# A change to a kernel

A Trainium2 kernel in raw Bass for eight cores. Each change is traced through the code before it is run; then its result is given, and at the end why.

## The inputs

From the reference program:

~~~python
kernel_name = 'mk_seq_postln_d1_jaxref_1024_66a343'
def setup_inputs(seed: int = 0):
    np.random.seed(seed)
    _w = jnp.asarray
    def _L0_attn_setup():
        import jax, jax.numpy as jnp
        import numpy as np
        B, N, D, H, BS = (4, 4096, 1024, 16, 64)
        key = jax.random.key(seed)
        ks = jax.random.split(key, 5)
        s = 0.02
        w = lambda k: jax.random.normal(k, (D, D), dtype=jnp.float32) * s
        return {'x': jax.random.normal(ks[0], (B, N, D), dtype=jnp.float32), 'Wq': w(ks[1]), 'bq': jnp.zeros((D,), jnp.float32), 'Wk': w(ks[2]), 'bk': jnp.zeros((D,), jnp.float32), 'Wv': w(ks[3]), 'bv': jnp.zeros((D,), jnp.float32), 'Wo': w(ks[4]), 'bo': jnp.zeros((D,), jnp.float32), 'global_indices': jnp.array([0, N // BS - 1], dtype=jnp.int32)}
    _L0_attn_in = _L0_attn_setup()
    def _L0_ffn_setup():
        import jax, jax.numpy as jnp
        import numpy as np
        B, S, D, H, E, K = (4, 2048, 1024, 4096, 4, 2)
        key = jax.random.key(seed)
        ks = jax.random.split(key, 7)
        s1 = 1.0 / np.sqrt(D)
        s2 = 1.0 / np.sqrt(H)
        return {'x': jax.random.normal(ks[0], (B, S, D), jnp.float32), 'w1': jax.random.uniform(ks[1], (E, D, H), jnp.float32, -s1, s1), 'b1': jax.random.uniform(ks[2], (E, H), jnp.float32, -s1, s1), 'w2': jax.random.uniform(ks[3], (E, H, D), jnp.float32, -s2, s2), 'b2': jax.random.uniform(ks[4], (E, D), jnp.float32, -s2, s2), 'wr': jax.random.uniform(ks[5], (D, E), jnp.float32, -s1, s1), 'br': jax.random.uniform(ks[6], (E,), jnp.float32, -s1, s1)}
    _L0_ffn_in = _L0_ffn_setup()
    _d = {
        "L0_attn_x": _L0_attn_in["x"],
        "L0_attn_Wq": _L0_attn_in["Wq"],
        "L0_attn_bq": _L0_attn_in["bq"],
        "L0_attn_Wk": _L0_attn_in["Wk"],
        "L0_attn_bk": _L0_attn_in["bk"],
        "L0_attn_Wv": _L0_attn_in["Wv"],
        "L0_attn_bv": _L0_attn_in["bv"],
        "L0_attn_Wo": _L0_attn_in["Wo"],
        "L0_attn_bo": _L0_attn_in["bo"],
        "L0_attn_global_indices": _L0_attn_in["global_indices"],
        "L0_ffn_w1": _L0_ffn_in["w1"],
        "L0_ffn_b1": _L0_ffn_in["b1"],
        "L0_ffn_w2": _L0_ffn_in["w2"],
        "L0_ffn_b2": _L0_ffn_in["b2"],
        "L0_ffn_wr": _L0_ffn_in["wr"],
        "L0_ffn_br": _L0_ffn_in["br"],
    }
    _x0 = _d["L0_attn_x"]
    _d["L0_attn_x"] = jax.random.normal(jax.random.fold_in(jax.random.key(seed), 1), (16, 2048, 1024), dtype=_x0.dtype)
    del _x0
    return _d
~~~

## The kernel

This version passes the check below. Parts that the changes do not touch are left out, as marked.

~~~python
from contextlib import ExitStack
import numpy as np
import concourse.bass as bass
import concourse.mybir as mybir
from concourse.bass_utils import run_bass_kernel_spmd
F32 = mybir.dt.float32
BF16 = mybir.dt.bfloat16
U32 = mybir.dt.uint32
AF = mybir.ActivationFunctionType
ALU = mybir.AluOpType
AX = mybir.AxisListType
N_CORES = 8
B_CORE = 2
SEQ = 2048
D = 1024
# ... lines 16 to 19 left out
E = 4
HID = 4096
TOK = B_CORE * SEQ
NPR = 8
NCH = SEQ // 128
NBLK = TOK // 128
TILE = 512
# ... lines 27 to 29 left out
NQ = [4 if o == "F" else 2 for o in ORDER]
QC = [sum(NQ[:j]) for j in range(NT + 1)]
# ... lines 32 to 45 stand in the diff
    "w1_ld0", "w1_ld1", "w1_ld2", "w1_ld3", "w1_ld4", "w1_ld5", "w1_ld6", "w1_ld7",
    "w2_ld0", "w2_ld1", "w2_ld2", "w2_ld3", "w2_ld4", "w2_ld5", "w2_ld6", "w2_ld7",
# ... lines 48 to 52 left out
def build_program(g_gather, g_keep):
    NK = len(g_keep)
    nc = bass.Bass("TRN2", target_bir_lowering=False)
    def hbm(name, shape, dt, kind="Internal"):
        return nc.dram_tensor(name, shape, dt, kind=kind).ap()
    IN = "ExternalInput"
    x_h = hbm("x", [TOK, D], F32, IN)
    xT_h = hbm("xT", [B_CORE, 4, 128, 8 * 512], F32, IN)
    wqk_h = hbm("wqk", [NPR, 128, 2 * D], F32, IN)
    wv_h = hbm("wv", [128, 8 * D], F32, IN)
    wo_h = hbm("wo", [128, 8 * D], F32, IN)
    bqk_h = hbm("bqk", [128, 16], F32, IN)
# ... lines 65 to 70 stand in the diff
    w2_h = hbm("w2", [8, E * 128, 4096], F32, IN)
    b2_h = hbm("b2", [E, D], F32, IN)
    y_h = hbm("y", [TOK, D], F32, "ExternalOutput")
    w1s = [hbm(f"w1s{k}", [E * 128, 4096], BF16) for k in range(8)]
    w2s = [hbm(f"w2s{k}", [E * 128, 4096], BF16) for k in range(8)]
    xs = hbm("xs", [TOK + TRASH, D], BF16)
    acc = [hbm(f"acc{i}", [TOK + TRASH, 512], F32) for i in range(2)]
    vt = hbm("vt", [VT * TILE, 2], U32)
    vt8 = vt.rearrange("(r q) w -> r (q w)", q=4)
    vt4 = vt.rearrange("(r q) w -> r (q w)", q=2)
    es = ExitStack()
    S = {n: es.enter_context(nc.semaphore(n)) for n in SEMS}
    def sb(es_, name, shape, dtype):
        return es_.enter_context(nc.sbuf_tensor(name, shape, dtype))
    def psum(name, shape, dtype):
        return es.enter_context(nc.psum_tensor(name, shape, dtype))
    ident = sb(es, "ident", [128, 128], BF16)
    ltri = sb(es, "ltri", [128, 128], BF16)
    ones_bf = sb(es, "ones_bf", [128, 128], BF16)
    ones32 = sb(es, "ones32", [128, 128], F32)
    epsc = sb(es, "epsc", [128, 1], F32)
    br_b = sb(es, "br_b", [128, E], F32)
    wts4 = sb(es, "wts4", [128, E], F32)
    ebase = sb(es, "ebase", [128, E], F32)
    k512 = sb(es, "k512", [128, 8], F32)
    iotu = sb(es, "iotu", [128, NT], F32)
    bse = sb(es, "bse", [128, 16], F32)
    iotp = sb(es, "iotp", [128, 1], F32)
# ... lines 99 to 104 stand in the diff
    mcar = sb(es, "mcar", [128, E], F32)
    mcar_bf = sb(es, "mcar_bf", [128, E], BF16)
    rtt = [sb(es, f"rtt{i}", [128, 8 * E], F32) for i in range(6)]
    rts = [sb(es, f"rts{i}", [128, 8], F32) for i in range(8)]
    vidx = sb(es, "vidx", [128, NT], U32)
    widx = sb(es, "widx", [128, NT], U32)
    dum = sb(es, "dum", [1, 1], F32)
    tab = sb(es, "tab", [128, 2 * QC[NT]], U32)
    es_a = ExitStack()
    wv = sb(es_a, "wv_sb", [128, 8 * D], BF16)
# ... lines 115 to 119 left out
    wo = sb(es_a, "wo_sb", [128, 8 * D], BF16)
    ctx = sb(es_a, "ctx", [128, NCH * D], BF16)
# ... lines 122 to 127 left out
    bq8 = sb(es_a, "bq8", [128, 8], F32)
# ... lines 129 to 133 left out
    ctxT = [sb(es_a, f"ctxT{i}", [128, D], BF16) for i in range(2)]
    xr = [sb(es_a, f"xr{i}", [128, D], F32) for i in range(3)]
    xb16 = [sb(es_a, f"xb16_{i}", [128, D], BF16) for i in range(2)]
    junk = sb(es_a, "junk", [128, D], BF16)
    with ExitStack() as e1:
        P = [sb(e1, f"P{i}", [128, 640], BF16) for i in range(3)]
        PT = [sb(e1, f"PT{i}", [128, 640], BF16) for i in range(2)]
# ... lines 141 to 149 stand in the diff
    bo_p = [ctx[:, 4 * D:5 * D], ctx[:, 5 * D:6 * D], ctx[:, 6 * D:7 * D]]
    junkF = junk.bitcast(F32)
    es_f = ExitStack()
# ... lines 153 to 173 left out
    psV = psum("psV", [128, 512], F32)
# ... lines 175 to 180 stand in the diff
        return [q2 for q2 in range(n2) if max(0, 2 * NQ[j] - 1 - n2 + q2) == at]
# ... lines 182 to 185 left out
    POS = {}
    nbank = [0, 0]
    def put(key, bank):
        POS[key] = (bank, nbank[bank])
# ... lines 190 to 243 left out
        return (0, 64) if keep[0] % 2 == 0 else (64, 128)
# ... lines 245 to 250 stand in the diff
        sp.dma_start(vt.rearrange("(t p q) w -> p t (q w)", p=128, q=4),
                     vinit.rearrange("p (t k) -> p t k", k=8)).then_inc(S["init_st"], 16)
        sp.dma_start(xs[TOK:TOK + TRASH, :].rearrange("(q p) d -> p q d", p=128),
                     zrow[:, :].unsqueeze(1).broadcast_to([128, 4, D])).then_inc(S["init_st"], 16)
        for i in range(2):
# ... lines 256 to 291 stand in the diff
                     b1_h.rearrange("(e p) k -> p e k", p=128)).then_inc(S["b1a_ld"], 16)
        for i in range(32):
            e, k = i // 8, i % 8
            if i:
                sp.wait_ge(S["csm"], 8 * i)
            if i == 0:
                sp.wait_ge(S["cast0"], 16 * 16)
# ... lines 299 to 316 left out
    def run_gpsimd(gp):
# ... lines 318 to 356 left out
        gp.affine_select(out=ident[:, :], in_=ident[:, :], compare_op=ALU.not_equal, fill=1.0,
                         base=0, pattern=[[-1, 128]], channel_multiplier=1)
        gp.affine_select(out=ltri[:, :], in_=ones_bf[:, :], compare_op=ALU.is_gt, fill=0.0,
                         base=0, pattern=[[1, 128]], channel_multiplier=-1).then_inc(S["const"], 1)
        jobs = [(w, s, k, e) for e in range(E) for k in range(8)
                for w, s in ((w1_h, w1s), (w2_h, w2s))]
        def cast(i):
            src, dst, k, e = jobs[i]
# ... lines 365 to 370 stand in the diff
                n = NPR * b + pr
# ... lines 372 to 374 left out
                if pr == NPR - 1 and b + 1 < B_CORE:
# ... lines 376 to 396 stand in the diff
        def load_rows(j):
# ... lines 398 to 405 left out
        def load_b1(j):
            if j:
                gp.wait_ge(S["h_act"], 32 * (j - 1) + 1)
            gp.indirect_dma_start(b1g[j % 2][:, :], None, b1_h,
                                  bass.IndirectOffsetOnAxis(ap=widx[:, j:j + 1], axis=0)).then_inc(S["b1_ld"], 16)
        def load_w(dst, srcs, sem, k, j):
            gp.indirect_dma_start(dst[:, 4096 * k:4096 * k + 4096], None, srcs[k],
                                  bass.IndirectOffsetOnAxis(ap=widx[:, j:j + 1], axis=0)).then_inc(S[f"{sem}{k}"], 16)
# ... lines 414 to 423 stand in the diff
        gp.wait_ge(S["vt_st"], 16 * 64)
# ... lines 425 to 463 left out
    def run_tensor(pe):
# ... lines 465 to 470 left out
        def kq_half(n, tt, which, half):
# ... lines 472 to 478 left out
            for dc in range(4 * half, 4 * half + 4):
                mm = pe.matmul(psP[bank][:, :], kq_col(n, which, dc),
                               xT[:, 4096 * tt + 512 * dc:4096 * tt + 512 * dc + 512], start=dc == 0, stop=dc == 7)
            if half:
                mm.then_inc(S[f"pp_ps{bank}"], 1)
        def kq_tile(n, tt, which):
            kq_half(n, tt, which, 0)
# ... lines 486 to 491 stand in the diff
                               wv[:, D * dc + 512 * half:D * dc + 512 * half + 512], start=dc == 0, stop=dc == 7)
            mm.then_inc(S[f"pp_ps{bank}"], 1)
        def scores(n, c):
            G = 16 * n + c
            if c == 0:
                bank, m = POS[("k", n, 3)]
                pe.wait_ge(S[f"pp_ev{bank}"], m + 1)
# ... lines 499 to 523 left out
        def turn(n, c):
            G = 16 * n + c
# ... lines 526 to 530 left out
            for u in range(2):
# ... lines 532 to 538 left out
                mm = pe.matmul(psT[:, o + 192:o + 320], p[:, 192:320], ident[:, :], start=True, stop=True,
                               is_transpose=True)
            mm.then_inc(S["t_ps"], 1)
        def values(n, c):
            G = 16 * n + c
            pe.wait_ge(S["pt_ev"], G + 1)
            if G:
                pe.wait_ge(S["nrm"], G)
            if c == 0:
# ... lines 548 to 553 stand in the diff
                o = 130 * u
                cl, ch = (c - 1) % NCH, (c + 1) % NCH
                pe.matmul(psV[:, o:o + 65], t[:, 0:128], vcol(c, h), start=u == 0, stop=False)
                pe.matmul(psV[64:128, o:o + 65], t[0:64, 128:192], vcol(ch, h)[0:64, :], start=False, stop=False)
                pe.matmul(psV[0:64, o:o + 65], t[64:128, 128:192], vcol(cl, h)[64:128, :], start=False, stop=False)
                mm = pe.matmul(psV[:, o + 65:o + 130], t[:, 192:320], vg[:, 65 * h:65 * h + 65], start=False,
                               stop=u == 1)
            mm.then_inc(S["pv_ps"], 1)
# ... lines 562 to 590 left out
        def ctx_turn(k):
# ... lines 592 to 600 left out
            for f in range(8):
                mm = pe.matmul(psT[:, 128 * f:128 * f + 128], ctx[:, D * c + 128 * f:D * c + 128 * f + 128],
                               ident[:, :], start=True, stop=True, is_transpose=True)
            mm.then_inc(S["ct_ps"], 1)
        def out_proj(k):
            c = k % NCH
            pe.wait_ge(S["ct_ev"], k + 1)
# ... lines 608 to 611 left out
            else:
# ... lines 613 to 618 stand in the diff
                    pe.matmul(psS[:, o:o + 512], ctxT[k % 2][:, 128 * dc:128 * dc + 128],
                              wo[:, D * dc + 512 * half:D * dc + 512 * half + 512], start=dc == 0, stop=False)
                pe.matmul(psS[:, o:o + 512], ones_bf[:, :], bo3[:, 512 * half:512 * half + 512], start=False,
                          stop=True).then_inc(S["o_ps"], 1)
        def ranks(g):
            pe.wait_ge(S["rt_m"], g + 1)
# ... lines 625 to 648 stand in the diff
            for n in range(NPR * b, NPR * b + NPR):
# ... lines 650 to 684 left out
            for c in range(NCH):
                k = NCH * b + c
                if b + 1 < B_CORE:
                    v_tile(b + 1, c, 0)
                    v_tile(b + 1, c, 1)
# ... lines 690 to 700 stand in the diff
            if QC[j] + q:
                pe.wait_ge(S["ft_ev"], QC[j] + q)
            else:
                pe.wait_ge(S["ct_ev"], NBLK)
            for dc in range(8):
                mm = pe.matmul(psT[:, 128 * dc:128 * dc + 128], xg[:, D * q + 128 * dc:D * q + 128 * dc + 128],
# ... lines 707 to 745 left out
        for half in range(2):
# ... lines 747 to 750 left out
    def run_scalar(ac):
        def q_evac(n, tt):
            bank, m = POS[("q", n, tt)]
            ac.wait_ge(S[f"pp_ps{bank}"], m + 1)
            if n == 0 and tt == 0:
                ac.wait_ge(S["bq8"], 1)
            ac.activation(qT[n % 2][:, 512 * tt:512 * tt + 512], psP[bank][:, :], AF.Identity,
                          bias=bq8[:, n % NPR:n % NPR + 1], scale=0.125).then_inc(S[f"pp_ev{bank}"], 1)
        def soft(n, c):
            G = 16 * n + c
# ... lines 761 to 768 stand in the diff
                              bias=nmx[G % 3][:, u:u + 1])
                a = ac.activation(P[G % 3][:, 320 * u + 192:320 * u + 320], psS[:, o + 192:o + 320], AF.Exp,
                                  bias=nmx[G % 3][:, 2 + u:3 + u])
            a.then_inc(S["exp"], 1)
        def turned(n, c):
            G = 16 * n + c
# ... lines 775 to 778 left out
        def row_soft(n, i, j):
            R = NK * n + i
# ... lines 781 to 794 left out
        for b in range(B_CORE):
# ... lines 796 to 814 left out
            def ctx_turned(k):
                ac.wait_ge(S["ct_ps"], k + 1)
                if k >= 2:
                    ac.wait_ge(S["o_ps"], 2 * (k - 1))
                ac.activation(ctxT[k % 2][:, :], psT[:, :], AF.Copy).then_inc(S["ct_ev"], 1)
            ctx_turned(NCH * b)
            for c in range(NCH):
# ... lines 822 to 846 stand in the diff
            w = 128 * NQ[j]
# ... lines 848 to 851 left out
            for hc in range(32):
# ... lines 853 to 856 left out
                ac.activation(hT[:, TILE * hc:TILE * hc + w], psS[:, 512 * (m % 4):512 * (m % 4) + w], AF.Gelu,
                              bias=b1g[j % 2][:, hc:hc + 1]).then_inc(S["h_act"], 1)
        for half in range(2):
# ... lines 860 to 871 left out
    def run_vector(v):
# ... lines 873 to 908 left out
        def maxes(n, c):
            G = 16 * n + c
# ... lines 911 to 913 left out
            s3 = psS[:, 1024 * (G % 2):1024 * (G % 2) + 1024].rearrange("p (u k) -> p u k", k=512)
            v.reduce_max(nmx[G % 3][:, 0:2], s3[:, :, 0:192], AX.X, negate=True)
            v.reduce_max(nmx[G % 3][:, 2:4], s3[:, :, 192:320], AX.X, negate=True).then_inc(S["mx"], 1)
# ... lines 917 to 924 stand in the diff
            v.reciprocal(rzt[:, :].unsqueeze(2), o4[:, :, 64:65]).then_inc(S["rz"], 1)
            v.wait_ge(S["rz"], G + 1)
            if G >= 2:
                v.wait_ge(S["ctx"], G - 1)
            v.tensor_tensor(ntmp[G % 2][:, :].rearrange("p (k w) -> p k w", w=64), o4[:, :, 0:64],
                            rzt[:, :].unsqueeze(2).broadcast_to([128, 4, 64]), ALU.mult).then_inc(S["nrm"], 1)
            v.wait_ge(S["nrm"], G + 1)
            parts = plain_parts(c)
# ... lines 933 to 942 left out
        def row_max(n, i, j):
            R = NK * n + i
# ... lines 945 to 955 left out
        def row_turned(n, i, half):
            R = NK * n + i
            bank, m = POS[("rt", n, i, half)]
            v.wait_ge(S[f"pp_ps{bank}"], m + 1)
            if R:
                before = (n, i - 1) if i else (n - 1, NK - 1)
                bank2, m2 = POS[("rv", *before)]
                v.wait_ge(S[f"pp_ps{bank2}"], m2 + 1)
            v.tensor_copy(PT_row[:, 1024 * half:1024 * half + 1024], psPb[bank][:, :]).then_inc(S[f"pp_ev{bank}"], 1)
        def row_normal(n, i):
            R, g = NK * n + i, g_keep[i]
            bank, m = POS[("rv", n, i)]
            v.wait_ge(S[f"pp_ps{bank}"], m + 1)
            v.reciprocal(rrzt[:, :], psP[bank][:, 64:65]).then_inc(S["rrz"], 1)
            v.wait_ge(S["rrz"], R + 1)
            for u in range(2):
                o = D * (g // 2) + 128 * (n % NPR) + 64 * u
# ... lines 973 to 1043 stand in the diff
        v.wait_ge(S["cst_ld"], 32)
        v.tensor_scalar(bq8[:, :], bqk[:, 0:8], 0.125, None, ALU.mult).then_inc(S["bq8"], 1)
        for tt in range(4):
            k_evac(0, tt)
# ... lines 1048 to 1053 stand in the diff
            rest = bo_r if i else bo_b
            v.tensor_copy(bo_p[i], rest).then_inc(S["bo_s"], 1)
            v.wait_ge(S["bo_s"], 2 * i + 1)
            v.tensor_copy(bo3[32 * i:32 * i + 1, :], bo_p[i][32 * i:32 * i + 1, :]).then_inc(S["bo3"], 1)
            v.tensor_tensor(bo_r, rest, bo_p[i], ALU.subtract).then_inc(S["bo_s"], 1)
            v.wait_ge(S["bo_s"], 2 * i + 2)
        for c in range(8, NCH):
# ... lines 1061 to 1066 stand in the diff
            for n in range(NPR * b, NPR * b + NPR):
                for c in range(NCH):
                    if c + 2 < NCH:
# ... lines 1070 to 1075 stand in the diff
                        if part[1] == 3:
                            g_copies(part[0])
                    if NK and c == 2:
# ... lines 1079 to 1096 left out
            if b + 1 < B_CORE:
                for tt in range(4):
                    k_evac(NPR, tt)
# ... lines 1100 to 1134 stand in the diff
        ne, ln, cum, dl = rts[0], rts[1], rts[2], rts[3]
        c48 = rtt[0][:, 0:32].rearrange("p (e k) -> p e k", k=8)
        step(v.tensor_copy(ne[:, 0:E], psV[:, 0:E]))
# ... lines 1138 to 1169 left out
        v.tensor_copy(vi3[:, :, 2:3], EJ[:, NFULL:NT].unsqueeze(2)).then_inc(S["idx"], 1)
# ... lines 1171 to 1175 left out
                          psT[:, :].rearrange("p (c t) -> p c t", t=128)).then_inc(S["ft_ev"], 1)
# ... lines 1177 to 1183 stand in the diff
        for q in range(NQ[0]):
# ... lines 1185 to 1257 left out
def kernel(L0_attn_x, L0_attn_Wq, L0_attn_bq, L0_attn_Wk, L0_attn_bk,
# ... lines 1259 to 1265 left out
    def f32(a):
        return np.ascontiguousarray(a, dtype=np.float32)
# ... lines 1268 to 1274 left out
    common = {
        "wqk": f32(wqk.transpose(3, 0, 1, 2, 4).reshape(NPR, 128, 2 * D)),
        "wv": by_part(L0_attn_Wv).reshape(128, 8 * D),
        "wo": by_part(L0_attn_Wo).reshape(128, 8 * D),
        "bqk": f32(np.concatenate([f32(L0_attn_bq).reshape(8, 128).T, f32(L0_attn_bk).reshape(8, 128).T], axis=1)),
# ... lines 1280 to 1285 stand in the diff
        "w2": f32(w2.reshape(8, E * 128, 4096)),
# ... lines 1287 to 1293 left out
        in_maps.append(dict(common, x=f32(shard.reshape(TOK, D)), xT=xT))
# ... lines 1295 to 1298 left out
~~~

## The check

Each version is built for the chip and then run in the instruction-level simulator with its race detector on. The run must end, and the outputs must be finite and agree with the reference within bounds. A version can fail by a data race, a semaphore race, a deadlock, NaN or inf, wrong values, a read of memory that it has not written, or a refusal by the build. The simulator fills memory that was never written with NaN and refuses most reads of bytes that still belong to an earlier tile. The race detector takes semaphore waits and drains, with what follows from them, as order. Queue order serves between TensorE's matmuls and transposes, except in the row-tile case below; on another engine it does not order a compute instruction's write after an earlier compute instruction's read, whatever the distance. It also counts as data races, when nothing orders them, two engines on one PSUM bank and 32-partition quadrant, reads included; two matmuls from different row tiles of one tiling mode into one bank and quadrant; and two Pool instructions in which different Q7 cores both read or both write the same 16 partitions, the cores being counted from each operand's start partition. A wait on an engine's compute instruction covers its earlier compute instructions. Most reads of SBUF or PSUM bytes last written under another tensor's name are refused, padding included.

## Change 1, to the kernel above

~~~diff
--- before.py
+++ after.py
@@ -32,14 +32,17 @@
 CS_HC = (1, 3, 4, 6, 7)
 CAP = TOK
 VT = 40
+GROUPS = ((0, 8), (8, 8), (16, 8), (24, 6), (30, 2))
+XLD = [(kind, NCH * b + c) for b in range(B_CORE) for kind in "wo" for c in range(NCH)]
+XIDX = {key: i for i, key in enumerate(XLD)}
 TRASH = 512
 SEMS = (
     "const", "vi", "cst_ld", "bo_ld", "bvb_ld", "wv_ld", "wo_ld", "wqk_ld0", "wqk_ld1",
-    "xt_ld0", "xt_ld1", "xt_ld2", "xt_ld3", "bq8", "init_st", "wrb_ld",
+    "xt_ld0", "xt_ld1", "xt_ld2", "xt_ld3", "bq8", "init_st", "wrb_ld", "rp_ld", "won_ld", "sm3", "wo_ps", "wow", "xws", "lg_ps", "lg_rd",
     "pp_ps0", "pp_ps1", "pp_ev0", "pp_ev1", "vg_cp", "g_cp", "gq_cp",
     "s_ps", "mx", "exp", "t_ps", "pt_ev", "pv_ps", "rz", "nrm", "ctx",
     "rmx", "rrz",
-    "ct_ps", "ct_ev", "o_ps", "r_add", "bst", "agg", "lnv", "rstd", "nmr", "x1", "lgt",
+    "ct_ps", "ct_ev", "o_ps", "r_add", "bst", "agg", "lnv", "rstd", "nmr", "x1",
     "xr_ld0", "xr_ld1", "xr_ld2", "bo_s", "bo3", "cvt", "acc_st0", "acc_st1", "acc_st2", "xs_st0", "xs_st1",
     "rt", "rt_m", "rt_d", "rt_e", "rk_ps", "rt_i", "mc", "vt_st", "cn_ps", "idx", "cz",
     "cast0", "castr",
@@ -65,6 +68,9 @@
     bv_h = hbm("bv", [D], F32, IN)
     bo_h = hbm("bo", [D], F32, IN)
     wr_h = hbm("wr", [E * D], F32, IN)
+    wrp_h = hbm("wrp", [128, 8 * E], F32, IN)
+    won_h = hbm("won", [128, 8 * D], F32, IN)
+    bop_h = hbm("bop", [128, 8], F32, IN)
     br_h = hbm("br", [E], F32, IN)
     w1_h = hbm("w1", [8, E * 128, 4096], F32, IN)
     b1_h = hbm("b1", [E * 128, 32], F32, IN)
@@ -99,6 +105,10 @@
     stat = [sb(es, f"stat{i}", [128, 12], F32) for i in range(2)]
     mv = [sb(es, f"mv{i}", [128, 4], F32) for i in range(2)]
     lgr = sb(es, "lgr", [128, NBLK * E], F32)
+    xw = sb(es, "xw", [128, NBLK * E], F32)
+    mva = sb(es, "mva", [128, NBLK * 4], F32)
+    wow = sb(es, "wow", [128, 8 * 3 * E], BF16)
+    wb = sb(es, "wb", [128, 2 * E], F32)
     dd = sb(es, "dd", [128, NBLK * 4], U32)
     slot = sb(es, "slot", [128, NBLK * 2], U32)
     msel = sb(es, "msel", [128, 8 * E], BF16)
@@ -141,9 +151,16 @@
         P_row = sb(e1, "P_row", [128, SEQ], BF16)
         PT_row = sb(e1, "PT_row", [128, SEQ], BF16)
         ntmp = [sb(e1, f"ntmp{i}", [128, 256], F32) for i in range(2)]
-    with ExitStack() as e2:
-        wr_b = sb(e2, "wr_b", [128, E * D], F32)
     es_a.close()
+    wr_b = wv.bitcast(F32)
+    won = ctx[:, 8 * D:16 * D]
+    wrp = ctx.bitcast(F32)[:, 3584:3584 + 32]
+    bop = ctx.bitcast(F32)[:, 3616:3624]
+    sm = ctx.bitcast(F32)[:, 3624:3664]
+    smr = ctx.bitcast(F32)[:, 3664:3704]
+    sm3 = ctx[:, 7424:7544]
+    wof = ctx.bitcast(F32)[:, 3800:3832]
+    wor = ctx.bitcast(F32)[:, 3840:3872]
     vinit = junk.bitcast(U32)[:, 0:VT * 8]
     zrow = xb16[0]
     bo_b, bo_r = ctx.bitcast(F32)[:, 0:D], ctx.bitcast(F32)[:, D:2 * D]
@@ -175,6 +192,15 @@
     gateF = tab.bitcast(F32)
     ddF = dd.bitcast(F32)
     NPAIRS = NPR * B_CORE
+    RANKS_AT = {}
+    for g, (k0, nb) in enumerate(GROUPS):
+        RANKS_AT.setdefault(min(k0 + nb + 1, k0 - k0 % NCH + NCH - 1), []).append(g)
+    PLACE_AT = {}
+    for g, (k0, nb) in enumerate(GROUPS):
+        if k0 + nb + 2 < k0 - k0 % NCH + NCH:
+            PLACE_AT.setdefault(k0 + nb + 2, []).append(g)
+    def n_acc(i):
+        return sum(1 for j in range(i % 3, i + 1, 3) if XLD[j][0] == "o")
     def next_rows(j, hf, q):
         n2 = NQ[j + 1] if j + 1 < NT else 0
         at = NQ[j] * hf + q
@@ -245,6 +271,8 @@
     def run_sync(sp):
         sp.dma_start(bqk[:, :], bqk_h).then_inc(S["cst_ld"], 16)
         sp.dma_start(br_b[:, :], br_h.partition_broadcast(128)).then_inc(S["cst_ld"], 16)
+        sp.dma_start(wrp, wrp_h).then_inc(S["rp_ld"], 16)
+        sp.dma_start(bop, bop_h).then_inc(S["rp_ld"], 16)
         sp.wait_ge(S["xt_ld3"], 16)
         sp.dma_start(bo_b, bo_h.partition_broadcast(128)).then_inc(S["bo_ld"], 16)
         sp.wait_ge(S["vi"], 2)
@@ -256,36 +284,39 @@
             sp.dma_start(acc[i][TOK:TOK + TRASH, :].rearrange("(q p) d -> p q d", p=128),
                          zrow.bitcast(F32)[:, 0:512].unsqueeze(1).broadcast_to([128, 4, 512])
                          ).then_inc(S["init_st"], 16)
-        def load_x(k):
-            if k >= 3:
-                sp.wait_ge(S[f"acc_st{k % 3}"], 32 * (k // 3))
-                sp.wait_ge(S["lgt"], E * (k - 2))
-            sp.dma_start(xr[k % 3][:, :], x_h[128 * k:128 * k + 128, :]).then_inc(S[f"xr_ld{k % 3}"], 16)
-        for k in range(3):
-            load_x(k)
+        def load_x(i):
+            if i >= 3:
+                kind, k = XLD[i - 3]
+                if kind == "w":
+                    sp.wait_ge(S["xws"], E * (k + 1))
+                else:
+                    sp.wait_ge(S[f"acc_st{i % 3}"], 32 * n_acc(i - 3))
+            k = XLD[i][1]
+            sp.dma_start(xr[i % 3][:, :], x_h[128 * k:128 * k + 128, :]).then_inc(S[f"xr_ld{i % 3}"], 16)
+        for i in range(3):
+            load_x(i)
         for b in range(B_CORE):
-            sp.wait_ge(S["pv_ps"], 128 * (b + 1))
-            sp.wait_ge(S["nrm"], 128 * (b + 1))
-            sp.wait_ge(S["ctx"], 128 * (b + 1))
-            if NK:
-                bank, m = POS[("rv", NPR * b + NPR - 1, NK - 1)]
-                sp.wait_ge(S[f"pp_ev{bank}"], m + 1)
+            for half in range(2):
+                bank, m = POS[("v", b, NCH - 1, half)]
+                sp.wait_ge(S[f"pp_ps{bank}"], m + 1)
             sp.dma_start(wr_b[:, :], wr_h.partition_broadcast(128)).then_inc(S["wrb_ld"], 16)
             for c in range(NCH):
+                load_x(XIDX["w", NCH * b + c] + 3)
+            for c in range(NCH):
                 k = NCH * b + c
+                i = XIDX["o", k]
                 sp.wait_ge(S["x1"], k + 1)
-                for i in range(2):
-                    sp.dma_start(acc[i][128 * k:128 * k + 128, :],
-                                 xr[k % 3][:, 512 * i:512 * i + 512]).then_inc(S[f"acc_st{k % 3}"], 16)
+                for h in range(2):
+                    sp.dma_start(acc[h][128 * k:128 * k + 128, :],
+                                 xr[i % 3][:, 512 * h:512 * h + 512]).then_inc(S[f"acc_st{i % 3}"], 16)
                 sp.wait_ge(S["cvt"], k + 1)
                 sp.dma_start(xs[128 * k:128 * k + 128, :], xb16[k % 2][:, :]).then_inc(S[f"xs_st{k % 2}"], 16)
-                if k + 3 < NBLK:
-                    load_x(k + 3)
+                if i + 3 < len(XLD):
+                    load_x(i + 3)
         sp.wait_ge(S["o_ps"], 2 * NBLK)
         sp.wait_ge(S["ct_ev"], NBLK)
-        sp.wait_ge(S["lgt"], E * NBLK)
         for i in range(3):
-            sp.wait_ge(S[f"acc_st{i}"], 32 * len(range(i, NBLK, 3)))
+            sp.wait_ge(S[f"acc_st{i}"], 32 * n_acc(len(XLD) - 3 + (i - len(XLD)) % 3))
         for i in range(2):
             sp.wait_ge(S[f"xs_st{i}"], 16 * 16)
         sp.dma_start(b1a[:, :].rearrange("p (e k) -> p e k", k=32),
@@ -365,6 +396,7 @@
             gp.dma_start(dst[k][128 * e:128 * e + 128, :],
                          src[k][128 * e:128 * e + 128, :]).then_inc(S["cast0" if e == 0 else "castr"], 16)
         load_wqk(1)
+        gp.dma_start(won, won_h).then_inc(S["won_ld"], 16)
         gp.dma_start(wo[:, :], wo_h).then_inc(S["wo_ld"], 16)
         for b in range(B_CORE):
             for pr in range(NPR):
@@ -376,21 +408,17 @@
                     bank, m = POS[("q", n, 3)]
                     gp.wait_ge(S[f"pp_ps{bank}"], m + 1)
                     load_xT(b + 1)
+                    gp.wait_ge(S["xws"], E * NCH * (b + 1))
+                    gp.dma_start(wv[:, :], wv_h).then_inc(S["wv_ld"], 16)
                 for i in range(4):
                     cast(4 * n + i)
-            for i in range(16):
-                if i == 0:
-                    gp.wait_ge(S["rt_i"], 2 * b + 1)
+            for g, (k0, nb) in enumerate(GROUPS):
+                if k0 // NCH == b:
+                    gp.wait_ge(S["rt_i"], g + 1)
                     gp.wait_ge(S["init_st"], 64)
-                j = 16 * 2 * b + i
-                gp.indirect_dma_start(vt, bass.IndirectOffsetOnAxis(ap=slot[:, j:j + 1], axis=0),
-                                      dd[:, 2 * j:2 * j + 2], None).then_inc(S["vt_st"], 16)
-            for i in range(16):
-                if i == 0:
-                    gp.wait_ge(S["rt_i"], 2 * b + 2)
-                j = 16 * (2 * b + 1) + i
-                gp.indirect_dma_start(vt, bass.IndirectOffsetOnAxis(ap=slot[:, j:j + 1], axis=0),
-                                      dd[:, 2 * j:2 * j + 2], None).then_inc(S["vt_st"], 16)
+                    for j in range(2 * k0, 2 * (k0 + nb)):
+                        gp.indirect_dma_start(vt, bass.IndirectOffsetOnAxis(ap=slot[:, j:j + 1], axis=0),
+                                              dd[:, 2 * j:2 * j + 2], None).then_inc(S["vt_st"], 16)
         def load_tab(j):
             gp.indirect_dma_start(tab[:, 2 * QC[j]:2 * QC[j + 1]], None, vt8 if NQ[j] == 4 else vt4,
                                   bass.IndirectOffsetOnAxis(ap=vidx[:, j:j + 1], axis=0)).then_inc(S["tab_ld"], 16)
@@ -414,10 +442,9 @@
         gp.wait_ge(S["idx"], 1)
         gp.wait_ge(S["cast0"], 16 * 16)
         gp.wait_ge(S["castr"], 48 * 16)
-        gp.wait_ge(S["lgt"], E * NBLK)
         gp.wait_ge(S["o_ps"], 2 * NBLK)
         for i in range(3):
-            gp.wait_ge(S[f"acc_st{i}"], 32 * len(range(i, NBLK, 3)))
+            gp.wait_ge(S[f"acc_st{i}"], 32 * n_acc(len(XLD) - 3 + (i - len(XLD)) % 3))
         for i in range(2):
             gp.wait_ge(S[f"xs_st{i}"], 16 * 16)
         load_w(w1sb, w1s, "w1_ld", 0, 0)
@@ -486,6 +513,8 @@
             kq_half(n, tt, which, 1)
         def v_tile(b, c, half):
             bank = claim(("v", b, c, half))
+            if c == 0 and half == 0:
+                pe.wait_ge(S["wv_ld"], 16 * (b + 1))
             for dc in range(8):
                 o = 4096 * (c // 4) + 512 * dc + 128 * (c % 4)
                 mm = pe.matmul(psP[bank][:, :], xT[:, o:o + 128],
@@ -548,6 +577,7 @@
                 pe.wait_ge(S["vg_cp"], n // NPR + 1)
                 if n == NPR:
                     pe.wait_ge(S["rt_i"], 2)
+                    pe.wait_ge(S["lg_rd"], NCH)
             for u in range(2):
                 h = 2 * (n % NPR) + u
                 t = PT[G % 2][:, 320 * u:320 * u + 320]
@@ -613,6 +643,13 @@
                 pe.wait_ge(S["r_add"], 2 * (k - 1))
             if k == 0:
                 pe.wait_ge(S["bo3"], 3)
+                pe.wait_ge(S["wow"], 1)
+            if k >= 2:
+                pe.wait_ge(S["lg_rd"], k - 1)
+            for dc in range(8):
+                mm = pe.matmul(psV[:, 288 + 16 * (k % 2):300 + 16 * (k % 2)], ctxT[k % 2][:, 128 * dc:128 * dc + 128],
+                               wow[:, 12 * dc:12 * dc + 12], start=dc == 0, stop=dc == 7)
+            mm.then_inc(S["lg_ps"], 1)
             for half in range(2):
                 o = 1024 * (c % 2) + 512 * half
                 for dc in range(8):
@@ -625,24 +662,30 @@
             if g:
                 pe.wait_ge(S["mc"], g)
                 pe.wait_ge(S["rt_i"], g)
-            pe.wait_ge(S["nrm"], 128 * (g // 2 + 1))
-            r3 = psV[:, 0:32].rearrange("p (b e) -> p b e", e=E)
-            m3 = msel[:, :].rearrange("p (b e) -> p b e", e=E)
-            pe.matmul(psV[:, 0:32], ltri[:, :], msel[:, :], start=True, stop=False)
-            for i in range(8):
+            k0, nb = GROUPS[g]
+            pe.wait_ge(S["nrm"], 128 * (k0 // NCH + 1))
+            pe.matmul(psV[:, 0:4 * nb], ltri[:, :], msel[:, 0:4 * nb], start=True, stop=False)
+            for i in range(nb):
                 pe.matmul(psV[:, 4 * i:4 * i + 4], ones_bf[:, :], mcar_bf[:, :], start=False, stop=False)
-            for i in range(7):
-                for i2 in range(i + 1, 8):
+            for i in range(nb - 1):
+                for i2 in range(i + 1, nb):
                     mm = pe.matmul(psV[:, 4 * i2:4 * i2 + 4], ones_bf[:, :], msel[:, 4 * i:4 * i + 4],
-                                   start=False, stop=i == 6)
+                                   start=False, stop=i == nb - 2)
             mm.then_inc(S["rk_ps"], 1)
         for tt in range(4):
             kq_tile(0, tt, 0)
             kq_tile(0, tt, 1)
-        pe.wait_ge(S["wv_ld"], 16)
         for c in range(NCH):
             v_tile(0, c, 0)
             v_tile(0, c, 1)
+        pe.wait_ge(S["won_ld"], 16)
+        pe.wait_ge(S["sm3"], 1)
+        for ic in range(8):
+            for oc in range(8):
+                pe.matmul(psV[:, 320 + 12 * ic:332 + 12 * ic], won[:, D * oc + 128 * ic:D * oc + 128 * ic + 128],
+                          sm3.rearrange("p (s k) -> p s k", k=40)[:, :, 4 * oc:4 * oc + 4], start=oc == 0, stop=oc == 7)
+        pe.matmul(psV[:, 416:440], ones_bf[:, :], sm3.rearrange("p (s k) -> p s k", k=40)[:, :, 32:40],
+                  start=True, stop=True).then_inc(S["wo_ps"], 1)
         for b in range(B_CORE):
             scores(NPR * b, 0)
             scores(NPR * b, 1)
@@ -690,11 +733,10 @@
                 if c + 1 < NCH:
                     ctx_turn(k + 1)
                 out_proj(k)
-                if c == 10:
-                    ranks(2 * b)
-            ranks(2 * b + 1)
-        pe.wait_ge(S["mc"], 4)
-        pe.wait_ge(S["rt_i"], 4)
+                for g in RANKS_AT.get(k, ()):
+                    ranks(g)
+        pe.wait_ge(S["mc"], len(GROUPS))
+        pe.wait_ge(S["rt_i"], len(GROUPS))
         pe.matmul(psV[:, 0:E], ones_bf[:, :], mcar_bf[:, :], start=True, stop=True).then_inc(S["cn_ps"], 1)
         def rows_turn(j, q):
             pe.wait_ge(S["xg_ld"], 16 * QC[j + 1])
@@ -761,8 +803,6 @@
             ac.wait_ge(S["mx"], G + 1)
             if G >= 3:
                 ac.wait_ge(S["t_ps"], G - 2)
-            if c == 0 and n == NPR:
-                ac.wait_ge(S["lgt"], E * NCH)
             for u in range(2):
                 o = 1024 * (G % 2) + 512 * u
                 ac.activation(P[G % 3][:, 320 * u:320 * u + 192], psS[:, o:o + 192], AF.Exp,
@@ -822,25 +862,24 @@
                 k = NCH * b + c
                 if c + 1 < NCH:
                     ctx_turned(k + 1)
-                i = k % 2
+                t = xr[XIDX["o", k] % 3]
+                m = 4 * k
                 ac.wait_ge(S["agg"], k + 1)
-                ac.activation(mv[i][:, 2:3], mv[i][:, 1:2], AF.Ln, bias=epsc[:, :]).then_inc(S["lnv"], 1)
+                ac.activation(mva[:, m + 2:m + 3], mva[:, m + 1:m + 2], AF.Ln, bias=epsc[:, :]).then_inc(S["lnv"], 1)
                 ac.wait_ge(S["lnv"], k + 1)
-                ac.activation(mv[i][:, 2:3], mv[i][:, 2:3], AF.Exp, scale=-0.5).then_inc(S["rstd"], 1)
+                ac.activation(mva[:, m + 2:m + 3], mva[:, m + 2:m + 3], AF.Exp, scale=-0.5).then_inc(S["rstd"], 1)
                 ac.wait_ge(S["nmr"], k + 1)
                 if k >= 2:
                     ac.wait_ge(S[f"xs_st{k % 2}"], 16 * (k // 2))
                 elif k == 0:
                     ac.wait_ge(S["init_st"], 64)
-                ac.activation(xb16[k % 2][:, :], xr[k % 3][:, :], AF.Identity, bias=mv[i][:, 3:4],
-                              scale=mv[i][:, 2:3]).then_inc(S["cvt"], 1)
-                ac.activation(xr[k % 3][:, :], xr[k % 3][:, :], AF.Identity, bias=mv[i][:, 3:4],
-                              scale=mv[i][:, 2:3]).then_inc(S["x1"], 1)
-                if c == 8:
-                    ac.wait_ge(S["rt_d"], 2 * b + 1)
-                    ac.activation(rts[5][:, :], rts[4][:, :], AF.Exp).then_inc(S["rt_e"], 1)
-            ac.wait_ge(S["rt_d"], 2 * b + 2)
-            ac.activation(rts[5][:, :], rts[4][:, :], AF.Exp).then_inc(S["rt_e"], 1)
+                ac.activation(xb16[k % 2][:, :], t[:, :], AF.Identity, bias=mva[:, m + 3:m + 4],
+                              scale=mva[:, m + 2:m + 3]).then_inc(S["cvt"], 1)
+                ac.activation(t[:, :], t[:, :], AF.Identity, bias=mva[:, m + 3:m + 4],
+                              scale=mva[:, m + 2:m + 3]).then_inc(S["x1"], 1)
+                for g in RANKS_AT.get(k, ()):
+                    ac.wait_ge(S["rt_d"], g + 1)
+                    ac.activation(rts[5][:, 0:GROUPS[g][1]], rts[4][:, 0:GROUPS[g][1]], AF.Exp).then_inc(S["rt_e"], 1)
         ac.wait_ge(S["b1a_ld"], 16)
         ac.activation(gb1a[:, :], b1a[:, :], AF.Gelu).then_inc(S["gb1a"], 1)
         for j in range(NT):
@@ -917,8 +956,6 @@
         def normal(n, c):
             G = 16 * n + c
             v.wait_ge(S["pv_ps"], G + 1)
-            if c == 0 and n == NPR:
-                v.wait_ge(S["lgt"], E * NCH)
             o4 = psV[:, 0:260].rearrange("p (k w) -> p k w", w=65)
             if G:
                 v.wait_ge(S["nrm"], G)
@@ -973,71 +1010,108 @@
                 cp = v.tensor_scalar(ctx[64 * (g % 2):64 * (g % 2) + 64, o:o + 64],
                                      psP[bank][64 * u:64 * u + 64, 0:64], rrzt[64 * u:64 * u + 64, :], None, ALU.mult)
             cp.then_inc(S[f"pp_ev{bank}"], 1)
-        def logits(k):
-            v.wait_ge(S["x1"], k + 1)
-            if k % NCH == 0:
-                v.wait_ge(S["wrb_ld"], 16 * (k // NCH + 1))
-            if k == 0:
+        def x_router(b, m):
+            k, e = NCH * b + m // E, m % E
+            i = XIDX["w", k]
+            v.wait_ge(S[f"xr_ld{i % 3}"], 16 * (i // 3 + 1))
+            if m == 0:
+                v.wait_ge(S["wrb_ld"], 16 * (b + 1))
+            if k == 0 and e == 0:
                 v.wait_ge(S["init_st"], 64)
-            for e in range(E):
-                if e or k:
-                    v.wait_ge(S["lgt"], E * k + e)
-                v.scalar_tensor_tensor(junk[:, :], xr[k % 3][:, :], 1.0, wr_b[:, D * e:D * e + D], ALU.mult,
-                                       ALU.mult, accum_out=lgr[:, E * k + e:E * k + e + 1]).then_inc(S["lgt"], 1)
+            else:
+                v.wait_ge(S["xws"], E * k + e)
+            v.scalar_tensor_tensor(junk[:, :], xr[i % 3][:, :], 1.0, wr_b[:, D * e:D * e + D], ALU.mult,
+                                   ALU.mult, accum_out=xw[:, E * k + e:E * k + e + 1]).then_inc(S["xws"], 1)
+        def in_three(parts, x, rest):
+            for i in range(3):
+                step(v.tensor_copy(parts[i], rest if i else x))
+                if i < 2:
+                    step(v.tensor_tensor(rest, rest if i else x, parts[i], ALU.subtract))
+        def router_small():
+            v.wait_ge(S["rp_ld"], 32)
+            step(v.tensor_copy(sm[:, 0:32], wrp))
+            w3 = wrp.rearrange("p (c e) -> p e c", e=E)
+            step(v.reduce_sum(sm[:, 32:36], w3, AX.X))
+            b3 = smr[:, 0:32].rearrange("p (e c) -> p e c", c=8)
+            step(v.tensor_tensor(b3, w3, bop.unsqueeze(1).broadcast_to([128, E, 8]), ALU.mult))
+            step(v.reduce_sum(sm[:, 36:40], b3, AX.X))
+            in_three([sm3[:, 40 * i:40 * i + 40] for i in range(3)], sm, smr)
+            v.memset(dum[:, :], 0.0).then_inc(S["sm3"], 1)
+        def router_out():
+            v.wait_ge(S["wo_ps"], 1)
+            step(v.reduce_sum(wof.rearrange("p (c e) -> p c e", e=E),
+                              psV[:, 320:416].rearrange("p (c s e) -> p c e s", s=3, e=E), AX.X))
+            step(v.reduce_sum(wb[:, :], psV[:, 416:440].rearrange("p (s k) -> p k s", s=3), AX.X))
+            w4 = wow[:, :].rearrange("p (c s e) -> p s c e", s=3, e=E)
+            in_three([w4[:, i] for i in range(3)], wof.rearrange("p (c e) -> p c e", e=E),
+                     wor.rearrange("p (c e) -> p c e", e=E))
+            v.memset(dum[:, :], 0.0).then_inc(S["wow"], 1)
         def step(op):
             nonlocal n_rt
             op.then_inc(S["rt"], 1)
             n_rt += 1
             v.wait_ge(S["rt"], n_rt)
-        def b84(t):
-            return t[:, :].rearrange("p (b e) -> p b e", e=E)
-        def wide(t):
-            return t[:, :].unsqueeze(2).broadcast_to([128, 8, E])
-        def each(t):
-            return t[:, :].unsqueeze(1).broadcast_to([128, 8, E])
         def choose(g):
+            k0, nb = GROUPS[g]
             if g:
                 v.wait_ge(S["rk_ps"], g)
                 v.wait_ge(S["rt_i"], g)
                 v.wait_ge(S["rt_e"], g)
-            v.wait_ge(S["lgt"], 8 * E * (g + 1))
+            v.wait_ge(S["lg_rd"], k0 + nb)
+            v.wait_ge(S["rstd"], k0 + nb)
+            def be(t):
+                return t[:, 0:E * nb].rearrange("p (b e) -> p b e", e=E)
+            def wide(t):
+                return t[:, 0:nb].unsqueeze(2).broadcast_to([128, nb, E])
+            def each(t):
+                return t[:, 0:E].unsqueeze(1).broadcast_to([128, nb, E])
             L, eq, sel1, L2, sel2, _ = rtt
             m1, mx, m2, mx2, df, e2, r1, g2 = rts
-            lg = lgr[:, 32 * g:32 * g + 32].rearrange("p (b e) -> p b e", e=E)
-            step(v.tensor_tensor(b84(L), lg, each(br_b), ALU.add))
-            step(v.reduce_max(m1[:, :], b84(L), AX.X))
-            step(v.tensor_tensor(b84(eq), b84(L), wide(m1), ALU.is_ge))
-            step(v.tensor_tensor(b84(eq), b84(eq), each(wts4), ALU.mult))
-            step(v.reduce_max(mx[:, :], b84(eq), AX.X))
-            step(v.tensor_tensor(b84(sel1), b84(eq), wide(mx), ALU.is_ge))
-            step(v.scalar_tensor_tensor(L2[:, :], sel1[:, :], -1e30, L[:, :], ALU.mult, ALU.add))
-            step(v.reduce_max(m2[:, :], b84(L2), AX.X))
-            step(v.tensor_tensor(b84(eq), b84(L2), wide(m2), ALU.is_ge))
-            step(v.tensor_tensor(b84(eq), b84(eq), each(wts4), ALU.mult))
-            step(v.reduce_max(mx2[:, :], b84(eq), AX.X))
-            step(v.tensor_tensor(b84(sel2), b84(eq), wide(mx2), ALU.is_ge))
-            v.tensor_tensor(msel[:, :], sel1[:, :], sel2[:, :], ALU.add).then_inc(S["rt_m"], 1)
-            v.tensor_tensor(df[:, :], m2[:, :], m1[:, :], ALU.subtract).then_inc(S["rt_d"], 1)
+            m4 = mva[:, 4 * k0:4 * (k0 + nb)].rearrange("p (b w) -> p b w", w=4)
+            q = slice(E * k0, E * (k0 + nb))
+            step(v.tensor_tensor(L[:, 0:E * nb], lgr[:, q], xw[:, q], ALU.add))
+            step(v.tensor_tensor(be(L), be(L), each(wb[:, E:2 * E]), ALU.add))
+            step(v.tensor_tensor(be(L2), m4[:, :, 0:1].broadcast_to([128, nb, E]), each(wb), ALU.mult))
+            step(v.tensor_tensor(be(L), be(L), be(L2), ALU.subtract))
+            step(v.tensor_tensor(be(L), be(L), m4[:, :, 2:3].broadcast_to([128, nb, E]), ALU.mult))
+            step(v.tensor_tensor(be(L), be(L), each(br_b), ALU.add))
+            step(v.reduce_max(m1[:, 0:nb], be(L), AX.X))
+            step(v.tensor_tensor(be(eq), be(L), wide(m1), ALU.is_ge))
+            step(v.tensor_tensor(be(eq), be(eq), each(wts4), ALU.mult))
+            step(v.reduce_max(mx[:, 0:nb], be(eq), AX.X))
+            step(v.tensor_tensor(be(sel1), be(eq), wide(mx), ALU.is_ge))
+            step(v.scalar_tensor_tensor(L2[:, 0:E * nb], sel1[:, 0:E * nb], -1e30, L[:, 0:E * nb], ALU.mult, ALU.add))
+            step(v.reduce_max(m2[:, 0:nb], be(L2), AX.X))
+            step(v.tensor_tensor(be(eq), be(L2), wide(m2), ALU.is_ge))
+            step(v.tensor_tensor(be(eq), be(eq), each(wts4), ALU.mult))
+            step(v.reduce_max(mx2[:, 0:nb], be(eq), AX.X))
+            step(v.tensor_tensor(be(sel2), be(eq), wide(mx2), ALU.is_ge))
+            v.tensor_tensor(msel[:, 0:E * nb], sel1[:, 0:E * nb], sel2[:, 0:E * nb], ALU.add).then_inc(S["rt_m"], 1)
+            v.tensor_tensor(df[:, 0:nb], m2[:, 0:nb], m1[:, 0:nb], ALU.subtract).then_inc(S["rt_d"], 1)
         def place(g):
+            k0, nb = GROUPS[g]
+            def be(t):
+                return t[:, 0:E * nb].rearrange("p (b e) -> p b e", e=E)
             L, eq, sel1, L2, sel2, vs = rtt
             m1, mx, m2, mx2, df, e2, r1, g2 = rts
             v.wait_ge(S["rt_e"], g + 1)
-            step(v.tensor_scalar(r1[:, :], e2[:, :], 1.0, None, ALU.add))
-            step(v.reciprocal(r1[:, :], r1[:, :]))
-            step(v.tensor_tensor(g2[:, :], e2[:, :], r1[:, :], ALU.mult))
-            d4 = ddF[:, 32 * g:32 * g + 32].rearrange("p (b k w) -> p b k w", k=2, w=2)
-            v.tensor_copy(d4[:, :, 0, 1], r1[:, :])
-            step(v.tensor_copy(d4[:, :, 1, 1], g2[:, :]))
+            step(v.tensor_scalar(r1[:, 0:nb], e2[:, 0:nb], 1.0, None, ALU.add))
+            step(v.reciprocal(r1[:, 0:nb], r1[:, 0:nb]))
+            step(v.tensor_tensor(g2[:, 0:nb], e2[:, 0:nb], r1[:, 0:nb], ALU.mult))
+            d4 = ddF[:, 4 * k0:4 * (k0 + nb)].rearrange("p (b k w) -> p b k w", k=2, w=2)
+            v.tensor_copy(d4[:, :, 0, 1], r1[:, 0:nb])
+            step(v.tensor_copy(d4[:, :, 1, 1], g2[:, 0:nb]))
             v.wait_ge(S["rk_ps"], g + 1)
-            step(v.tensor_tensor(b84(vs), psV[:, 0:32].rearrange("p (b e) -> p b e", e=E), each(ebase), ALU.add))
-            step(v.tensor_tensor(L[:, :], sel1[:, :], vs[:, :], ALU.mult))
-            step(v.reduce_sum(m1[:, :], b84(L), AX.X))
-            step(v.tensor_tensor(L[:, :], sel2[:, :], vs[:, :], ALU.mult))
-            step(v.reduce_sum(m2[:, :], b84(L), AX.X))
-            s3 = slot[:, 16 * g:16 * g + 16].rearrange("p (b k) -> p b k", k=2)
-            v.tensor_copy(s3[:, :, 0], m1[:, :])
-            v.tensor_copy(s3[:, :, 1], m2[:, :]).then_inc(S["rt_i"], 1)
-            step(v.reduce_sum(mx[:, 0:E], msel[:, :].rearrange("p (b e) -> p e b", e=E), AX.X))
+            step(v.tensor_tensor(be(vs), psV[:, 0:E * nb].rearrange("p (b e) -> p b e", e=E),
+                                 ebase[:, :].unsqueeze(1).broadcast_to([128, nb, E]), ALU.add))
+            step(v.tensor_tensor(L[:, 0:E * nb], sel1[:, 0:E * nb], vs[:, 0:E * nb], ALU.mult))
+            step(v.reduce_sum(m1[:, 0:nb], be(L), AX.X))
+            step(v.tensor_tensor(L[:, 0:E * nb], sel2[:, 0:E * nb], vs[:, 0:E * nb], ALU.mult))
+            step(v.reduce_sum(m2[:, 0:nb], be(L), AX.X))
+            s3 = slot[:, 2 * k0:2 * (k0 + nb)].rearrange("p (b k) -> p b k", k=2)
+            v.tensor_copy(s3[:, :, 0], m1[:, 0:nb])
+            v.tensor_copy(s3[:, :, 1], m2[:, 0:nb]).then_inc(S["rt_i"], 1)
+            step(v.reduce_sum(mx[:, 0:E], msel[:, 0:E * nb].rearrange("p (b e) -> p e b", e=E), AX.X))
             step(v.tensor_tensor(mcar[:, :], mcar[:, :], mx[:, 0:E], ALU.add))
             v.tensor_copy(mcar_bf[:, :], mcar[:, :]).then_inc(S["mc"], 1)
             v.wait_ge(S["mc"], g + 1)
@@ -1048,6 +1122,7 @@
         v.wait_ge(S["bvb_ld"], 16)
         for c in range(8):
             v_evac(0, c)
+        router_small()
         v.wait_ge(S["const"], 1)
         v.wait_ge(S["bo_ld"], 16)
         for i in range(3):
@@ -1061,6 +1136,7 @@
             v_evac(0, c)
         g_copies(0)
         vg_copies(0)
+        router_out()
         for b in range(B_CORE):
             maxes(NPR * b, 0)
             maxes(NPR * b, 1)
@@ -1070,6 +1146,9 @@
                         maxes(n, c + 2)
                     elif kq_in_pair(n):
                         maxes(n + 1, c + 2 - NCH)
+                    for m in range(E * NCH):
+                        if 7 * m // 4 == 16 * (n % NPR) + c:
+                            x_router(b, m)
                     part = kq_part(n, c)
                     if part and part[2] == 0 and part[3] == 1:
                         k_evac(part[0], part[1])
@@ -1100,35 +1179,36 @@
                 g_copies(NPR)
             for c in range(NCH):
                 k = NCH * b + c
-                i = k % 2
+                i, x = k % 2, XIDX["o", k]
                 if b + 1 < B_CORE:
                     v_evac(b + 1, c)
-                v.wait_ge(S[f"xr_ld{k % 3}"], 16 * (k // 3 + 1))
+                v.wait_ge(S["lg_ps"], k + 1)
+                v.reduce_sum(lgr[:, E * k:E * k + E], psV[:, 288 + 16 * i:300 + 16 * i].rearrange(
+                    "p (s e) -> p e s", e=E), AX.X).then_inc(S["lg_rd"], 1)
+                v.wait_ge(S[f"xr_ld{x % 3}"], 16 * (x // 3 + 1))
                 for half in range(2):
                     v.wait_ge(S["o_ps"], 2 * k + half + 1)
                     o = 1024 * (c % 2) + 512 * half
-                    t = xr[k % 3][:, 512 * half:512 * half + 512]
+                    t = xr[x % 3][:, 512 * half:512 * half + 512]
                     v.tensor_tensor(t, psS[:, o:o + 512], t, ALU.add).then_inc(S["r_add"], 1)
                     v.wait_ge(S["r_add"], 2 * k + half + 1)
                     if k >= 2 and half == 0:
                         v.wait_ge(S["agg"], k - 1)
-                        v.wait_ge(S["x1"], k - 1)
                     v.bn_stats(stat[i][:, 6 * half:6 * half + 6], t).then_inc(S["bst"], 1)
                 v.wait_ge(S["bst"], 2 * k + 2)
-                v.bn_aggr(mv[i][:, 0:2], stat[i][:, :]).then_inc(S["agg"], 1)
-                if c:
-                    logits(k - 1)
+                v.bn_aggr(mva[:, 4 * k:4 * k + 2], stat[i][:, :]).then_inc(S["agg"], 1)
+                for g in PLACE_AT.get(k, ()):
+                    place(g)
                 v.wait_ge(S["rstd"], k + 1)
                 v.wait_ge(S["agg"], k + 1)
-                v.scalar_tensor_tensor(mv[i][:, 3:4], mv[i][:, 0:1], -1.0, mv[i][:, 2:3], ALU.mult,
-                                       ALU.mult).then_inc(S["nmr"], 1)
-                if c == 8:
-                    choose(2 * b)
-                if c == 12:
-                    place(2 * b)
-            logits(NCH * b + NCH - 1)
-            choose(2 * b + 1)
-            place(2 * b + 1)
+                v.scalar_tensor_tensor(mva[:, 4 * k + 3:4 * k + 4], mva[:, 4 * k:4 * k + 1], -1.0,
+                                       mva[:, 4 * k + 2:4 * k + 3], ALU.mult, ALU.mult).then_inc(S["nmr"], 1)
+                for g, (k0, nb) in enumerate(GROUPS):
+                    if k == k0 + nb - 1:
+                        choose(g)
+            for g, (k0, nb) in enumerate(GROUPS):
+                if k0 // NCH == b and g not in sum(PLACE_AT.values(), []):
+                    place(g)
             if b + 1 < B_CORE:
                 vg_copies(b + 1)
         v.wait_ge(S["cn_ps"], 1)
@@ -1177,7 +1257,7 @@
         n_cs = 0
         v.wait_ge(S["o_ps"], 2 * NBLK)
         for i in range(3):
-            v.wait_ge(S[f"acc_st{i}"], 32 * len(range(i, NBLK, 3)))
+            v.wait_ge(S[f"acc_st{i}"], 32 * n_acc(len(XLD) - 3 + (i - len(XLD)) % 3))
         for i in range(2):
             v.wait_ge(S[f"xs_st{i}"], 16 * 16)
         v.memset(cacc[:, :], 0.0).then_inc(S["cz"], 1)
@@ -1280,6 +1360,9 @@
         "bv": f32(L0_attn_bv),
         "bo": f32(L0_attn_bo),
         "wr": f32(f32(L0_ffn_wr).T.reshape(E * D)),
+        "wrp": f32(f32(L0_ffn_wr).reshape(8, 128, E).transpose(1, 0, 2).reshape(128, 8 * E)),
+        "won": f32(f32(L0_attn_Wo).reshape(8, 128, D).transpose(1, 0, 2).reshape(128, 8 * D)),
+        "bop": f32(f32(L0_attn_bo).reshape(8, 128).T),
         "br": f32(L0_ffn_br),
         "w1": f32(w1.reshape(8, E * 128, 4096)),
         "b1": f32(f32(L0_ffn_b1).reshape(E, 32, 128).transpose(0, 2, 1).reshape(E * 128, 32)),
~~~

### Trace

1. Inventory, in diff order.
   - Constants: GROUPS, XLD, XIDX; semaphores added, `lgt` dropped.
   - Inputs: wrp, won, bop.
   - SBUF: xw, mva, wow and wb added (512+512+192+32 B). wr_b moves onto wv; won, wrp, bop, sm, smr, sm3, wof and wor move onto ctx.
   - Tables: RANKS_AT, PLACE_AT, n_acc.
   - Sync: rp loads, a 64-entry x stream, wr_b load behind v tiles, end waits.
   - Pool: won load, wv reload, five scatter groups.
   - Tensor: router product into psV 320:440, logits into psV 288:316, ranks by group.
   - Scalar: mva in place of mv, group Exp.
   - Vector: x_router, router_small, router_out, choose/place by group, `reduce_sum` of psV.
   - Host: three arrays.

2. Do the ctx aliases overlap? In bf16 columns, bo_b and bo_r hold 0:4096 and bo_p 4096:7168. Then wrp 7168:7232, bop 7232:7248, sm 7248:7328, smr 7328:7408, sm3 7424:7544, wof 7600:7664, wor 7680:7744, won 8192:16384. They are disjoint. Readers wait `rp_ld` 32, `won_ld` 16, `sm3` 1 and `wo_ps` 1. The Vector chain is stepped, and attention output reaches ctx only after `router_out`. This closes.

3. Does wr_b on wv fit and stay ordered? 8192 bf16 is 4096 fp32, equal to E*D. The load waits for v(b,15,half) on `pp_ps`. The reload of wv waits `xws` 64, and the last m = 63 sits at 7*63//4 = 110, in pair 6. `v_tile(1,0,0)` waits `wv_ld` 32. Closed.

4. The x stream. Indices 0..15 are w, 16..31 o, 32..47 w, 48..63 o. `load_x(3)` waits `xws` 4; `load_x(19)` waits `acc_st1` at 32*n_acc(16) = 32; `load_x(50)` waits `xws` 128. For the end waits, i=0 gives 63, i=1 gives 61, i=2 gives 62, each congruent to its slot. The dropped waits for `lgt` E*NBLK are replaced by `xws` 128 seen on Sync, and by `idx` on Pool. Closed.

5. The small product. Each ic group in psV runs start to stop before the next start clears the bank's bits, and the data stays. The columns end at 440, within 512. The moving operand has 12 or 24 columns. `router_out` reads only after `wo_ps`. Closed.

6. Logits: is double buffering inside psV enough? psV is [128, 512] fp32, exactly one bank; the two slots 288:300 and 304:316 are in it. PE waits `pe.wait_ge(S["lg_rd"], k - 1)` and writes logits(k). Vector waits `lg_ps` k+1 and reads with `v.reduce_sum(lgr..., psV[...])`, then adds `lg_rd`.
   - At k = 17, PE needs `lg_rd` 16, which covers reads 0..15. The read of k = 16 may still be running while PE writes slot 1 in the same bank and the same four quadrants.
   - The Trainium skill's PSUM page says disjoint columns of one bank and quadrant still collide, and that the guard must go by bank.

7. Does another wait order that pair? `r_add` 32 covers Vector iterations up to 15; the read of k = 16 comes in iteration 16, before its own adds. `ct_ev` 18 comes from Scalar's `ctx_turned(17)`, issued at the start of its iteration 16, behind waits on Vector's iteration 15 at most. For b = 1 no v_tile runs, so no `pp_ev` wait helps. The remaining lines of `ctx_turn` and `out_proj` are left out; no printed line closes the pair. The slots protect bytes, not the bank.

8. `place(0)` on Vector at k = 10 reads psV 0:32 after `rk_ps` 1. Logits(11) needs `lg_rd` 10, and iteration 10 has already brought it to 11 before place(0). So PE may write the bank while place reads it: a second unordered pair of the same kind.

9. The group schedule.
   - RANKS_AT: group 0 at 9; group 1 at min(17,15) = 15; group 2 at 25; groups 3 and 4 at 31.
   - PLACE_AT: group 0 at 10 and group 2 at 26. Group 1 gives 18 < 16, false. Group 3 gives 32 < 32, false. Group 4 gives 34 < 32, false. So 1, 3 and 4 are placed after their loops.
   - Choose: at k = 7, 15, 23, 29 and 31.

10. Are choose's waits met? choose(1) needs `rt_i` 1 from place(0) at 10: met. choose(2) needs 2; place(1) ends batch 0: met. choose(3) at 29 needs 3; place(2) at 26: met. choose(4) at 31 needs `rt_i` 4, produced by place(3). But place(3) is on the same Vector queue after the loop, behind choose(4). Vector would wait on itself: a certain hang, at the last block.

11. Remaining places. The ranks loops work for nb = 2 (i = 0, i2 = 1, stop true). mva has a column per block, so the removed `x1` wait is not needed for its reuse. The Pool scatters cover 2*k0 to 2*(k0+nb), 64 in all. The moved small operands are SBUF or PSUM on Vector, and the fp32 to bf16 load of won is on Pool, where the DMA page puts casts. No build refusal is seen; permanent SBUF growth is 1248 B.

12. Weighing. Two faults stand: the unordered accesses to the psV bank, which begin in the output-projection loops, and the self-wait of choose(4) at k = 31. Both follow from printed waits. The bank pair at k = 17 and the place(0) pair at k = 10 come well before block 31, and the detector goes by order, not luck of timing. The forecast is a data race on psV, with the hang behind it as the alternative if races are reported only for a run that ends.

Verdict before the run: it fails with a data race (chance of passing: 2 in 100).

### Result

The version failed with a data race.

~~~text
PsumBankConflict: PSUM bank conflict (core 0): PE WRITE(psV) and the earlier DVE READ(psV) both use PSUM bank 7, partitions 0-31, and nothing orders them: the earlier instruction is DVE instruction #911 and engine PE is only synchronized with DVE instructions through #910.
Prior Instruction I-33855 : DVE TensorReduce out=[dt.float32@lgr_set:[[128, 128], [1, 4]]] in=[dt.float32@psV_set+288:[[512, 128], [1, 4], [4, 3]]] op=AluOpType.add axis=AxisListType.X  update:S[lg_rd]++1
Current Instruction I-8206 :  PE Matmult out=[dt.float32@psV_set+304:[[512, 128], [1, 12]]] in=[dt.bfloat16@wow_set:[[96, 128], [1, 12]], dt.bfloat16@ctxT1_set:[[1024, 128], [1, 128]]] start_tensor_calc=True stop_tensor_calc=False tile_size=(128, 128) tile_position=(0, 0) 
~~~

## Trying a fix

Step 6 found this pair: the DVE TensorReduce #911 reads psV+288 in bank 7, the PE Matmult writes psV+304 from ctxT1, and PE is synchronized only through #910. The patch also covers steps 8 and 10, and the same unguarded read before `ranks`.

~~~diff
--- before.py
+++ after.py
@@ -645,6 +645,8 @@
                 pe.wait_ge(S["bo3"], 3)
                 pe.wait_ge(S["wow"], 1)
-            if k >= 2:
-                pe.wait_ge(S["lg_rd"], k - 1)
+            if k:
+                pe.wait_ge(S["lg_rd"], k)
+            for g in PLACE_AT.get(k - 1, ()):
+                pe.wait_ge(S["rt_i"], g + 1)
             for dc in range(8):
                 mm = pe.matmul(psV[:, 288 + 16 * (k % 2):300 + 16 * (k % 2)], ctxT[k % 2][:, 128 * dc:128 * dc + 128],
@@ -735,4 +737,5 @@
                 out_proj(k)
                 for g in RANKS_AT.get(k, ()):
+                    pe.wait_ge(S["lg_rd"], k + 1)
                     ranks(g)
         pe.wait_ge(S["mc"], len(GROUPS))
@@ -1206,7 +1209,9 @@
                 for g, (k0, nb) in enumerate(GROUPS):
                     if k == k0 + nb - 1:
+                        if k0 % NCH and g - 1 not in sum(PLACE_AT.values(), []):
+                            place(g - 1)
                         choose(g)
             for g, (k0, nb) in enumerate(GROUPS):
-                if k0 // NCH == b and g not in sum(PLACE_AT.values(), []):
+                if k0 + nb == NCH * (b + 1):
                     place(g)
             if b + 1 < B_CORE:
~~~

Each logits write now follows the previous read; logits 11 and 27 also follow place(0) and place(2), and `ranks` follows the read of its own block. Vector runs place(3) before choose(4); groups 1 and 4 remain for the loop ends, so each group is placed once. The new waits name work that precedes them without a cycle. The remaining risks are left-out lines, hazards from dropped `lgt` waits, and router values never yet compared. Chance of passing: 77 in 100.

The patched version passed the check.

The run confirms that the patched version ends, free of reported races and with values in bounds; it was not run on a chip. The patch cures the bank fault with real waits. It gives up the overlap of a block's logits matmuls with the previous block's logits read, so the second slot at 304:316 no longer serves a purpose. No run tested the `ranks` wait, the `rt_i` wait or the `place(3)` hunk alone, so none is proven separately.

## Why change 1 failed

The deciding rule is in the Trainium skill's PSUM page: two engines on one bank and quadrant collide, whatever the columns. Before the change the logits were made on Vector from SBUF, and in the output-projection loops the printed uses of psV were `ranks` and `place`, ordered by `rk_ps` and `rt_i`.

The reported pair is the logits write of block 1 against the read of block 0. The read goes to `lgr_set` with no offset, so k = 0. The write is for an odd k, and k = 3 would already wait for `lg_rd` 2. At k = 1 the guard `if k >= 2:` skips the wait altogether; at later k it leaves the read of block k-1 open.

The same page reports PSUM_COLLISION and wrong reads when such accesses overlap in time, so results on a chip can be wrong.

The trace in hindsight. Steps 6 and 7 decided it: slots guard bytes, not the bank. They worked k = 17; the reported instance is k = 1, where no `lg_rd` wait exists.

Step 7 rested in part on left-out lines of `ctx_turn` and `out_proj`; the message settles that they did not order the reported pair. Step 8's pair rests on the printed waits, with the same lines left out, and was not reported; the patched version waits for `rt_i` g+1 before the next logits. Step 10's self-wait follows from the printed lines but no run reached it: `choose(4)` at k = 31 needs `rt_i` 4. The patched version lacks it, because Vector runs `place(3)` in iteration 31 just before `choose(4)`.

To carry over. When a change double-buffers small PSUM results by column inside one bank, check from the second trip on that each access to that bank is ordered against the other engine's accesses to the same bank and quadrants, whatever their columns, and not only against those to its own slot.
